# A change to a kernel

A Trainium2 kernel in raw Bass. Each change is traced through the code before it is run; then its result is given, and at the end why.

## The inputs

The reference program's inputs, by name, type and shape:

~~~text
x: float32 [1250, 512]
src: int32 [41250]
dst: int32 [41250]
edge_attr_20: float32 [41250, 20]
edge_attr_3: float32 [41250, 3]
edge_weight: float32 [41250]
L0_gnn_W_in2f_s: float32 [128, 128]
L0_gnn_W_in2f_v: float32 [128, 128]
L0_gnn_Wf1: float32 [20, 128]
L0_gnn_bf1: float32 [128]
L0_gnn_Wf2: float32 [128, 768]
L0_gnn_bf2: float32 [768]
L0_gnn_W1_s: float32 [256, 128]
L0_gnn_W1_v: float32 [256, 128]
L0_gnn_W2_s: float32 [128, 128]
L0_gnn_W2_v: float32 [128, 128]
L0_ffn_Wg: float32 [512, 8]
L0_ffn_W1: float32 [8, 512, 1024]
L0_ffn_b1: float32 [8, 1024]
L0_ffn_W2: float32 [8, 1024, 512]
L0_ffn_b2: float32 [8, 512]
~~~

## The kernel

This version passes the check below. Parts that the changes do not touch are left out, as marked.

~~~python
import math
from contextlib import ExitStack
import numpy as np
import concourse.bass as bass
from concourse import mybir
from concourse.alu_op_type import AluOpType as ALU
F32 = mybir.dt.float32
I32 = mybir.dt.int32
BF16 = mybir.dt.bfloat16
F16 = mybir.dt.float16
ACT = mybir.ActivationFunctionType
AX = mybir.AxisListType
P = 128
NODES, HID, FDIM, EDGES, RBF = 1250, 512, 128, 41250, 20
BLOCKS = 10
BP = NODES // BLOCKS
BUCKETS = 20
WIDE = 64
NCOLS = -(-EDGES // P)
PADDED = NCOLS * P
# ... lines 21 to 28 stand in the diff
def by_scalar(n):
    return n % 9 % 2 == 1
def by_pool(n):
    return n >= 8 * BESIDE and n % 9 in (4, 8)
OFFERED = [n for n in range(NCOLS) if by_pool(n)]
TURNS = [n for n in range(NCOLS) if by_scalar(n)]
POSITIVE = len(TURNS)
LEAST = 46
FRACTION = 7
SIGN = 256
# ... lines 39 to 44 stand in the diff
GRING = 6
PRING = 4
SRING = 3
SUM_BANKS = (0, 1, 7)
BODIES = QUADS // RING
REC = 32
PARTS = 4
R_W, R_VEC, R_LOCAL, R_DST = 20, 21, 24, 25
MAGIC = 12582912.0
INVALID = 64.0
EPS = 1e-5
LOG2 = math.log(2.0)
Y0 = 1.0 / math.sqrt(4.0 * math.pi)
Y1 = math.sqrt(3.0 / (4.0 * math.pi))
EXPERTS, FFN = 8, 1024
CAP = max(NODES * 2 // EXPERTS, 1)
RCH = 3
ROWS = (128, 120, 64)
ROW_AT = (0, 128, 248)
HTAIL = ROWS[2]
HALVES = 2
RANKS = CAP + HTAIL
HK, FK = HID // P, FFN // P
SEARCH, UNROLL = 15, 5
TOK = 6
W_A, W_Q, W_D, W_B = range(4)
P_A, P_D, P_Q, P_B, PRODS = 0, 1, 4, 5, 8
SUM_A, SUM_D0, SUM_C0, SUM_B = 0, 1, 4, 7
SUMS = 8 * BP
class Chain:
    def __init__(self, eng, sem, n=0):
        self.eng, self.sem, self.n = eng, sem, n
    def add(self, ins):
        self.n += 1
        ins.then_inc(self.sem, 1)
    def wait(self):
        self.eng.wait_ge(self.sem, self.n)
    def __call__(self, ins):
        self.add(ins)
        self.wait()
def hold(eng, semaphore, value, passed):
    eng.wait_ge(semaphore, value)
    eng.sem_inc(passed, 1)
def build(nc, x, src, rec_in, w_s, w_v, wf1, bf1, wf2, bf2, w1s, w1v, w2s, w2v,
          wg, wu, bu, wd, bd, out):
    ctx = ExitStack()
    with ctx:
        def sb(name, shape, dtype=F32):
            return ctx.enter_context(nc.sbuf_tensor(name, shape, dtype))
        def sem(name):
            return ctx.enter_context(nc.semaphore(name))
        table_d = nc.dram_tensor("table_d", [NODES, HID], F32, kind="Internal").ap()
# ... lines 97 to 105 left out
        sums = region_s[:, 0:BUCKETS * HID]
        sums_t = region_u[:, 0:BLOCKS * SUMS]
        x1 = region_x[0:BP, :].rearrange("p (t h) -> p t h", t=BLOCKS)
        def by_bucket(flat):
            return flat.rearrange("p (b j) -> p b j", b=BUCKETS)
        masks = region_x[:, 0:BUCKETS * NCOLS // 2].bitcast(BF16)
        at_planes = BUCKETS * NCOLS // 2
        planes = region_x[:, at_planes:at_planes + PLANES * NCOLS].rearrange("p (k j) -> p k j", k=PLANES)
        target, local, bucket, bad = (planes[:, k, :] for k in range(PLANES))
        scan = region_r[:, 0:BUCKETS * NCOLS]
        at_slots = OH_RING * TILES // 2
# ... lines 117 to 120 left out
        gath = sb("gath", [P, GRING, HID])
        prod = sb("prod", [P, PRING, PRODS, FDIM])
        squares = prod[:, 2:4, :, :].rearrange("p a b c -> p (a b c)")[:, 0:4 * NCOLS].rearrange("p (k j) -> p k j", k=4)
        oneh = sb("oneh", [P, PRING, 4, WIDE])
        recs = sb("recs", [P, RING, QUAD, REC])
        rec_t = sb("rec_t", [P, RING, P])
        h_t = sb("h_t", [P, RING, QUAD * P])
        soft = sb("soft", [P, 2, QUAD * P])
# ... lines 129 to 134 left out
        parts = [h_flat[:, k * TILES:(k + 1) * TILES] for k in range(2)]
        cnt, before, total, off, ends, tiles, upto, base, row_at = (
            h_flat[:, k * BUCKETS:(k + 1) * BUCKETS] for k in range(9))
        at_map = 9 * BUCKETS
        bucket_le = h_flat[:, at_map:at_map + TCOLS * BUCKETS].rearrange("p (k b) -> p k b", k=TCOLS)
# ... lines 140 to 143 left out
        iota_i = sb("iota_i", [P, TILES], I32)
# ... lines 145 to 150 left out
        wf1_sb = sb("wf1_sb", [P, QUAD, FDIM])
# ... lines 152 to 174 left out
        inv_i = sb("inv_i", [P, TILES], I32)
# ... lines 176 to 184 left out
        ps_c = PS[:, 5, 0:2 * BUCKETS]
        ps_inv = PS[:, 1, 0:TILES]
# ... lines 187 to 196 left out
        pool_passed = sem("pool_passed")
# ... lines 198 to 234 left out
        recs_in = [sem(f"recs_in{r}") for r in range(RING)]
        rows_in = [sem(f"rows_in{g}") for g in range(GRING)]
        rec_t_ready = sem("rec_t_ready")
# ... lines 238 to 245 left out
        prod_ready = sem("prod_ready")
# ... lines 247 to 291 left out
        prod_f = prod[:, :, :, :].rearrange("p a b c -> p (a b c)")
# ... lines 293 to 336 left out
        with nc.Block() as block:
            @block.sync
            def _(sp):
# ... lines 340 to 342 left out
                for to, of in ((w_in[:, 0, :], w_s), (w_in[:, 1, :], w_v),
                               *((wf1_sb[k * REC:k * REC + RBF, k, :], wf1) for k in range(QUAD)),
                               (wf2_raw, wf2[:, 0:4 * FDIM]),
                               (bf2_raw, bf2.rearrange("(a n) -> a n", a=1)[:, 0:4 * FDIM].to_broadcast(
# ... lines 347 to 365 left out
                sp.dma_start(by_bucket(sums), c_rep[:, :].unsqueeze(1).to_broadcast([P, BUCKETS, HID])).then_inc(s_zero, 16)
                sp.dma_start(bu_raw[:, :], bu.rearrange("e (k f) -> (e k) f", f=P)).then_inc(s_bu, 16)
                for t in range(0, BLOCKS, 2):
                    sp.wait_ge(prod_ready, 8 * QUAD + 2 * QUAD * t)
                    sp.dma_start(x1[:, t:t + 2, :], x.rearrange("(p t) h -> p t h", t=BLOCKS)[:, t:t + 2, :]
                                 ).then_inc(s_x1, 16)
                for part in range(2 * PARTS):
                    sp.wait_ge(prod_ready, (32 + 3 * part) * QUAD)
                    (load_up, load_down)[part // PARTS](sp, 1, 1, part % PARTS)
            @block.gpsimd
            def _(pool):
                link = Chain(pool, s_pool)
                nc.gpsimd.iota(iota_i[:, :], pattern=[[1, TILES]], base=0, channel_multiplier=0).then_inc(s_const, 1)
# ... lines 379 to 399 left out
                def directions():
# ... lines 401 to 408 left out
                    link(nc.gpsimd.tensor_tensor(vec, vec, out_.unsqueeze(2).to_broadcast([P, NCOLS, 3]), ALU.mult))
# ... lines 410 to 412 left out
                def weights():
                    pool.wait_ge(s_small, 16 * (11 + QUAD))
# ... lines 415 to 417 left out
                    def by_parts(out_, raw):
                        for to, at, f in ((W_A, 0, Y0), (W_Q, half, Y1), (W_B, 1, Y1 / math.sqrt(3.0)),
                                          (W_D, half + 1, Y0)):
                            link(nc.gpsimd.tensor_scalar(out_[:, to, :], raw[:, at:at + half - 1:2], f, None, ALU.mult))
                    by_parts(wf2_sb, wf2_raw)
                    by_parts(crow, bf2_raw)
                    link(nc.gpsimd.tensor_scalar(b1col[:, 1:2], b1col[:, 0:1], -1.0, None, ALU.mult))
                    link(nc.gpsimd.tensor_scalar(b1col[:, 2:3], b1col[:, 0:1], LOG2, None, ALU.subtract))
                    link(nc.gpsimd.tensor_scalar(b1rep[:, :], ones[:, 0:96], b1col[:, 2:3], None, ALU.mult))
                    link(nc.gpsimd.tensor_scalar(w2s_x[:, EXPERTS:], w2_sb[:, 0, :], 1.0 / math.sqrt(FDIM), None, ALU.mult))
                    link(nc.gpsimd.tensor_scalar(w2v_g[:, 0:FDIM], w2_sb[:, 1, :],
                                                 1.0 / math.sqrt(FDIM * 2 * FDIM), None, ALU.mult))
                    link(nc.gpsimd.memset(c_sb[:, :], 0.0))
                    link(nc.gpsimd.memset(ones_c[:, :], 1.0))
                    pool.sem_inc(s_cps, 1)
                def split_constants():
                    pool.wait_ge(s_cps, 3)
                    link(nc.gpsimd.tensor_tensor(crow, crow, c_raw.rearrange("p (k f) -> p k f", k=4), ALU.add))
                    for n in range(3):
                        link(nc.gpsimd.tensor_copy(cpart, crow))
                        link(nc.gpsimd.tensor_copy(c_sb[32 * n:32 * n + 1, :],
                                                   cpart[32 * n:32 * n + 1].rearrange("p k f -> p (k f)")))
                        link(nc.gpsimd.tensor_tensor(crow, crow, cpart, ALU.subtract))
                    pool.sem_inc(s_wready, 1)
                weights()
                lengths()
                directions()
                split_constants()
                def offered_one_hots():
                    pool.wait_ge(i_name, 1)
                    for n in OFFERED:
                        j = column(n)
                        pool.wait_ge(i_done, n - OH_RING + 1)
                        nc.gpsimd.tensor_scalar(slot_oh[:, n % OH_RING, :], iota_h[:, 0:P], bucket[:, j:j + 1],
                                                name[:, j:j + 1], ALU.is_equal, ALU.mult).then_inc(i_hot, 1)
                offered_one_hots()
                pool.wait_ge(s_table, 16 * (BLOCKS // 2))
                def gather_record(t):
                    q, k = t // QUAD, t % QUAD
                    if q >= RING:
                        hold(pool, prod_ready, t - RING * QUAD + 1, pool_passed)
                        pool.wait_ge(ohy_ready, t - RING * QUAD + 1)
                    nc.gpsimd.indirect_dma_start(
                        out=recs[:, q % RING, k, :], out_offset=None, in_=rec_d,
                        in_offset=bass.IndirectOffsetOnAxis(ap=inv_i[:, t:t + 1], axis=0)).then_inc(recs_in[q % RING], 16)
# ... lines 463 to 469 stand in the diff
                        out=gath[:, t % GRING, :], out_offset=None, in_=table_d,
                        in_offset=bass.IndirectOffsetOnAxis(
                            ap=recs[:, q % RING, k, R_DST:R_DST + 1].bitcast(I32), axis=0)).then_inc(rows_in[t % GRING], 16)
                pool.wait_ge(s_recd, 32)
                hold(pool, i_ready, 1, pool_passed)
# ... lines 475 to 482 stand in the diff
            def _(act):
                def evacuate_x(t):
                    act.wait_ge(s_xt, t + 1)
                    nc.scalar.copy(prod[:, t % 2, 0:4, 0:BP],
                                   PS[:, 2 + t % 2, 0:4 * BP].rearrange("p (k n) -> p k n", k=4)).then_inc(s_xte, 1)
                def evacuate_table(t):
                    act.wait_ge(s_tab, t + 1)
                    nc.scalar.copy(tab_sb[0:BP, t, :], PS[0:BP, 6 + t % 2, :]).then_inc(s_tabe, 1)
                def distance(m):
                    j = column(TURNS[m])
                    if m == 0:
                        act.wait_ge(i_name, 1)
                    if m >= FAR:
                        act.wait_ge(i_slot, m - FAR + 1)
                    nc.scalar.activation(far[:, m % FAR, :], iota_h[:, 0:P], ACT.Abs, bias=bucket[:, j:j + 1],
                                         scale=-1.0).then_inc(i_far, 1)
                def slot_one_hot(m):
                    n = TURNS[m]
                    j = column(n)
                    act.wait_ge(i_far, m + 1)
                    if n >= OH_RING:
                        act.wait_ge(i_done, n - OH_RING + 1)
                    nc.scalar.activation(slot_oh[:, n % OH_RING, :], far[:, m % FAR, :], ACT.Relu, bias=name[:, j:j + 1],
                                         scale=minus_name[:, j:j + 1]).then_inc(i_slot, 1)
                def slot_columns(first, last):
                    turns = range(scalars_until(first), scalars_until(last))
                    for m in turns:
                        distance(m)
                        if m > turns[0]:
                            slot_one_hot(m - 1)
                    slot_one_hot(turns[-1])
                act.wait_ge(s_x, 16)
                for t in range(BLOCKS):
                    nc.scalar.activation(tab_sb[0:BP, t, :], x_sb[0:BP, t, :], ACT.Copy, scale=-1.0 / HID,
                                         accum_out=x_stat[0:BP, 0, t:t + 1]).then_inc(s_mean, 1)
                for t in range(BLOCKS):
                    act.wait_ge(s_mean, t + 1)
                    nc.scalar.activation(tab_sb[0:BP, t, :], x_sb[0:BP, t, :], ACT.Square, bias=x_stat[0:BP, 0, t:t + 1],
                                         accum_out=x_stat[0:BP, 1, t:t + 1]).then_inc(s_mean, 1)
                act.wait_ge(s_var, 1)
                nc.scalar.activation(rstd[0:BP, 1, :], rstd[0:BP, 0, :], ACT.Sqrt).then_inc(s_rt, 1)
                act.wait_ge(s_norm, 1)
                for t in range(BLOCKS):
# ... lines 526 to 534 left out
                        nc.scalar.activation(squares[:, 0, :], squares[:, 3, :], ACT.Sqrt).then_inc(s_rt, 1)
                    slot_columns(BESIDE * t, BESIDE * t + BESIDE // 2)
                    evacuate_table(t)
                    if t + 2 < BLOCKS:
                        evacuate_x(t + 2)
                    slot_columns(BESIDE * t + BESIDE // 2, BESIDE * (t + 1))
                slot_columns(BESIDE * BLOCKS, NCOLS)
                nc.scalar.preload_act_table_set("natural_log_exp_and_others")
                act.wait_ge(s_wready, 2)
                act.wait_ge(s_cps, 4)
                act.wait_ge(s_zero, 16)
                nc.scalar.copy(c_rep[:, :], ps_d).then_inc(s_cps, 1)
                act.wait_ge(i_done, NCOLS)
                act.wait_ge(s_fold, 1)
                nc.scalar.copy(w_t.rearrange("p k f -> p (k f)"), ps_fold).then_inc(s_folded, 1)
                act.wait_ge(s_fold, 2)
                nc.scalar.copy(fold[:, FDIM:FDIM + 5 * EXPERTS], ps_fold[:, 0:5 * EXPERTS]).then_inc(s_folded, 1)
                act.wait_ge(s_fold, 3)
                for n in range(2):
                    at = n * (FDIM + 3 * EXPERTS)
                    nc.scalar.copy(w12[:, n, :, EXPERTS:],
                                   ps_fold[:, at:at + FDIM].unsqueeze(1).to_broadcast([P, 3, FDIM]))
                    nc.scalar.copy(w12[:, n, :, 0:EXPERTS],
                                   ps_fold[:, at + FDIM:at + FDIM + 3 * EXPERTS].rearrange("p (i e) -> p i e", i=3)
                                   ).then_inc(s_folded, 1)
                act.wait_ge(s_folded, 4)
                def size_of_z(q):
                    act.wait_ge(m1_done, q + 1)
                    nc.scalar.activation(soft[:, 0, :], ps_h, ACT.Abs, bias=b1col[:, 0:1]).then_inc(soft_chain, 1)
                def exp_of_z(q):
                    act.wait_ge(soft_chain, 2 * q + 1)
                    nc.scalar.activation(soft[:, 0, :], soft[:, 0, :], ACT.Exp, scale=-1.0).then_inc(soft_chain, 1)
                def log_of_z(q, first=False):
                    act.wait_ge(soft_chain, 2 * q + 2)
                    if not first:
                        act.wait_ge(h_ready, q)
                    nc.scalar.activation(soft[:, 1, :], soft[:, 0, :], ACT.Ln, bias=1.0).then_inc(ln_ready, 1)
                def scaled_one_hots(t, r, k, slot):
                    act.wait_ge(oh_ready, t + 1)
                    for i in range(3):
                        last = nc.scalar.activation(oneh[:, slot, 1 + i, :], oneh[:, slot, 0, :], ACT.Copy,
                                                    scale=recs[:, r, k, R_VEC + i:R_VEC + i + 1])
                    last.then_inc(ohy_ready, 1)
                def seed(t, slot):
                    act.wait_ge(prod_ready, t - PRING + 1)
# ... lines 580 to 598 stand in the diff
                for r in range(RING):
                    step(r, r, first=r == 0)
                with act.Fori(1, BODIES) as i:
                    for r in range(RING):
                        step(i * RING + r, r)
                for q in range(BODIES * RING, QUADS):
                    step(q, q % RING, left=QUADS - 1 - q)
            @block.vector
            def _(dve):
                link = Chain(dve, s_v)
                def newton_rsqrt(out_, v, root, tmp):
                    link(nc.vector.reciprocal(out_, root))
                    link(nc.vector.tensor_tensor(tmp, out_, out_, ALU.mult))
                    link(nc.vector.tensor_tensor(tmp, tmp, v, ALU.mult))
                    link(nc.vector.tensor_scalar(tmp, tmp, -0.5, 1.5, ALU.mult, ALU.add))
                    link(nc.vector.tensor_tensor(out_, out_, tmp, ALU.mult))
                def rounded(out_, in_, scale, shift):
                    link(nc.vector.tensor_scalar(out_, in_, scale, shift, ALU.mult, ALU.add))
                    link(nc.vector.tensor_scalar(out_, out_, MAGIC, None, ALU.add))
                    link(nc.vector.tensor_scalar(out_, out_, MAGIC, None, ALU.subtract))
                tail = slice(NCOLS - TAIL, NCOLS)
                def count_edges():
                    link(nc.vector.tensor_copy(target, src_i))
                    rounded(local, target, 1.0 / BUCKETS, -0.475)
                    link(nc.vector.scalar_tensor_tensor(out=bucket, in0=local, scalar=-float(BUCKETS), in1=target,
                                                        op0=ALU.mult, op1=ALU.add))
                    link(nc.vector.tensor_scalar(bad[:, tail], target[:, tail], NODES - 0.5, INVALID, ALU.is_ge, ALU.mult))
                    link(nc.vector.tensor_tensor(bucket[:, tail], bucket[:, tail], bad[:, tail], ALU.add))
                    for b in range(BUCKETS):
                        link.add(nc.vector.tensor_scalar(by_bucket(masks)[:, b, :], bucket, float(b), None, ALU.is_equal))
                    link.wait()
                    link(nc.vector.tensor_tensor_scan(scan, masks, masks, 0.0, ALU.add, ALU.bypass))
                    link(nc.vector.tensor_copy(ends, by_bucket(scan)[:, :, NCOLS - 1]))
                    link.add(nc.vector.tensor_copy(cnt[:, 0:1], ends[:, 0:1]))
                    link.add(nc.vector.tensor_tensor(cnt[:, 1:], ends[:, 1:], ends[:, :-1], ALU.subtract))
                    link.wait()
                    dve.sem_inc(s_tot, 1)
                def place_buckets():
                    dve.wait_ge(s_base, 1)
                    link(nc.vector.tensor_copy(h_flat[:, BUCKETS:3 * BUCKETS], ps_c))
                    rounded(tiles, total, 1.0 / P, 0.498)
                    link(nc.vector.tensor_tensor_scan(upto, tiles, tiles, 0.0, ALU.add, ALU.bypass))
                    link(nc.vector.tensor_tensor(base, upto, tiles, ALU.subtract))
# ... lines 642 to 645 left out
                def pick_places():
                    at = by_bucket(scan)
                    for b in range(BUCKETS):
# ... lines 649 to 670 left out
                def map_tiles():
                    link(nc.vector.tensor_copy(tile_f[:, 0], tile_i[:, :]))
                    link(nc.vector.tensor_tensor(bucket_le, tile_f[:, 0].unsqueeze(2).to_broadcast([P, TCOLS, BUCKETS]),
                                                 upto.unsqueeze(1).to_broadcast([P, TCOLS, BUCKETS]), ALU.is_ge))
                    link(nc.vector.tensor_reduce(tile_f[:, 1], bucket_le, AX.X, ALU.add))
                    link(nc.vector.tensor_scalar(tile_f[:, 1], tile_f[:, 1], BUCKETS - 1.0, float(HID), ALU.min, ALU.mult))
                    dve.sem_inc(s_map, 1)
                def node_logits():
                    def over_experts(column):
                        return column.unsqueeze(2).to_broadcast([BP, BLOCKS, EXPERTS])
                    link(nc.vector.tensor_tensor(base_lg[:, :, :], ps_lg, over_experts(rstd[0:BP, 1, :]), ALU.mult))
                    dve.wait_ge(s_folded, 2)
                    link(nc.vector.tensor_tensor(mean_lg[:, :, :], cs[0:BP].unsqueeze(1).to_broadcast([BP, BLOCKS, EXPERTS]),
                                                 over_experts(x_stat[0:BP, 0, :]), ALU.mult))
                    link(nc.vector.tensor_tensor(base_lg[:, :, :], base_lg[:, :, :], mean_lg[:, :, :], ALU.subtract))
                def column_one_hots(n):
# ... lines 687 to 689 left out
                    last = nc.vector.tensor_scalar(tile_oh[:, slot, :], iota_h[:, 0:TILES], target[:, j:j + 1], None,
                                                   ALU.is_equal)
                    if not by_scalar(n) and not by_pool(n):
                        last = nc.vector.tensor_scalar(slot_oh[:, slot, :], iota_h[:, 0:P], bucket[:, j:j + 1],
                                                       name[:, j:j + 1], ALU.is_equal, ALU.mult)
                    last.then_inc(i_oh, 1)
                def read_names():
                    part, at = parts[0].bitcast(I32), parts[1].bitcast(I32)
                    bits = ps_inv.bitcast(I32)
                    link(nc.vector.tensor_scalar(part, bits, 23 - FRACTION, (1 << FRACTION) - 1, ALU.logical_shift_right,
                                                 ALU.bitwise_and))
                    link(nc.vector.tensor_scalar(at, bits, 23, None, ALU.logical_shift_right))
                    link(nc.vector.scalar_tensor_tensor(out=parts[0], in0=part, scalar=float(NCOLS), in1=at,
                                                        op0=ALU.mult, op1=ALU.add))
                    link(nc.vector.tensor_scalar(parts[1], at, float(SIGN), float(POSITIVE - SIGN), ALU.is_ge, ALU.mult))
                    link(nc.vector.tensor_tensor(parts[0], parts[0], parts[1], ALU.add))
                    link(nc.vector.tensor_scalar(inv_i[:, :], parts[0], 1.0 - LEAST, 0.0, ALU.add, ALU.max))
                link(nc.vector.memset(wf1_sb[:, :, :], 0.0))
                dve.sem_inc(s_wready, 1)
                dve.wait_ge(s_src, 16)
                count_edges()
                dve.sem_inc(s_local, 1)
                dve.wait_ge(s_const, 8)
                link(nc.vector.tensor_copy(iota_f[:, :], iota_i[:, 0:WIDE]))
                link(nc.vector.tensor_scalar(name_i, name_i, 23 - FRACTION, None, ALU.logical_shift_left))
                link(nc.vector.tensor_copy(iota_h[:, 0:TILES], iota_i[:, :]))
                node_variance()
                place_buckets()
                node_scales()
                pick_places()
                split_places()
                map_tiles()
                for j in range(NCOLS):
                    column_one_hots(j)
                    if j == 3 * BESIDE:
                        dve.wait_ge(s_rt, 2)
                        nc.vector.reciprocal(squares[:, 1, :], squares[:, 0, :]).then_inc(s_recip, 1)
                dve.wait_ge(s_mapped, 1)
                link(nc.vector.tensor_copy(map_i[:, :], PS[0:1, 4, 0:TCOLS * P]))
                dve.wait_ge(i_done, NCOLS)
                read_names()
                dve.sem_inc(i_ready, 1)
                dve.wait_ge(s_zero, 16)
                node_logits()
                def hidden(q, r):
# ... lines 735 to 746 stand in the diff
                                            rec[:, R_W:R_W + 1], ALU.is_equal, ALU.mult).then_inc(oh_ready, 1)
                def products(t, r, k, slot, body):
                    g, turn = (QUAD * r + k) % GRING, (QUAD * r + k) // GRING
                    s, v = gath[:, g, 0:FDIM], gath[:, g, FDIM:].rearrange("p (i f) -> p i f", i=3)
                    w = ps_w[slot].rearrange("p (k f) -> p k f", k=4)
                    dve.wait_ge(rows_in[g], body * 32 + 16 * turn + 16)
# ... lines 753 to 763 stand in the diff
                    if not first:
                        dve.wait_ge(flushed, t)
                    block = sums[:, bass.ds(at, HID)]
                    nc.vector.tensor_tensor(block, block, PS[:, bank, :], ALU.add).then_inc(flushed, 1)
                def flush_of(q, r, k, first=False):
# ... lines 769 to 791 stand in the diff
                transpose_records(0, 0)
                hidden(0, 0)
                transpose_records(1, 0)
                for r in range(RING):
                    step(r, r, 0, first=r == 0)
                with dve.Fori(1, BODIES) as i:
                    for r in range(RING):
# ... lines 799 to 805 stand in the diff
                pe.wait_ge(s_tot, 1)
                nc.tensor.matmul(ps_c[:, 0:BUCKETS], lower[:, :], cnt, start=True, stop=True)
                nc.tensor.matmul(ps_c[:, BUCKETS:2 * BUCKETS], ones[:, :], cnt, start=False, stop=True,
                                 skip_group_check=True).then_inc(s_base, 1)
                for b in range(BUCKETS):
                    pe.wait_ge(s_pick, b + 1)
                    last = nc.tensor.matmul(ps_place, ident[:, :], by_bucket(scan)[:, b, :], start=b == 0,
                                            stop=b == BUCKETS - 1)
                last.then_inc(s_place, 1)
                def transpose_x(t):
                    pe.wait_ge(s_xn, t + 1)
                    if t >= 2:
                        pe.wait_ge(s_xte, t - 1)
                    for k in range(4):
                        cols = x_sb[0:BP, t, 0:FDIM] if k == 0 else x_sb[0:BP, t, FDIM + k - 1:HID:3]
                        last = nc.tensor.transpose(PS[:, 2 + t % 2, k * BP:(k + 1) * BP], cols, ident[0:BP, 0:BP])
                    last.then_inc(s_xt, 1)
                def table_block(t):
                    pe.wait_ge(s_xte, t + 1)
                    pe.wait_ge(i_name, 1)
                    for k in range(4):
                        nc.tensor.matmul(ps_lg[:, t, :], prod[:, t % 2, k, 0:BP], wg_sb[:, k, :], start=k == 0, stop=k == 3,
                                         skip_group_check=True)
                    if t >= 2:
                        pe.wait_ge(s_tabe, t - 1)
                    for k in range(4):
                        last = nc.tensor.matmul(PS[0:BP, 6 + t % 2, k * FDIM:(k + 1) * FDIM],
                                                prod[:, t % 2, k, 0:BP], w_in[:, min(k, 1), :],
                                                start=k == 0, stop=k == 3, skip_group_check=True)
                    last.then_inc(s_tab, 1)
                def add_column(n):
                    slot = n % OH_RING
                    pe.wait_ge(i_oh, n + 1)
                    if by_scalar(n):
                        pe.wait_ge(i_slot, scalars_until(n) + 1)
                    if by_pool(n):
                        pe.wait_ge(i_hot, OFFERED.index(n) + 1)
                    nc.tensor.matmul(ps_inv, slot_oh[:, slot, :], tile_oh[:, slot, :], start=n == 0, stop=n == NCOLS - 1
                                     ).then_inc(i_done, 1)
                transpose_x(0)
                transpose_x(1)
                pe.wait_ge(s_cps, 1)
                nc.tensor.matmul(ps_d[0:96, :], b1rep[:, :], wf2_sb[:, :, :].rearrange("p k f -> p (k f)"),
                                 start=True, stop=True).then_inc(s_cps, 1)
# ... lines 850 to 875 left out
                                     start=True, stop=True)
                    for k in range(4):
                        nc.tensor.matmul(ps_fold[:, 3 * EXPERTS:4 * EXPERTS], ones[:, :], wg_sb[:, k, :], start=False,
                                         stop=k == 3, skip_group_check=True)
                    nc.tensor.matmul(ps_fold[:, 4 * EXPERTS:5 * EXPERTS], w_t[:, 2, :], wg_sb[:, 0, :], start=False,
                                     stop=True, skip_group_check=True).then_inc(s_fold, 1)
                    pe.wait_ge(s_folded, 2)
                    for n in range(2):
                        at = n * (FDIM + 3 * EXPERTS)
                        last = nc.tensor.matmul(ps_fold[:, at:at + FDIM + 3 * EXPERTS], w_t[:, n, :], w2v_g,
                                                start=n == 0, stop=True, skip_group_check=True)
                    last.then_inc(s_fold, 1)
                fold_weights()
                def first_layer(q, r):
                    pe.wait_ge(rec_t_ready, q + 1)
                    for k in range(QUAD):
                        to = ps_h.rearrange("p (k g e) -> p k g e", k=QUAD, g=QUAD)[:, :, k, :]
                        last = nc.tensor.matmul(to, wf1_sb[:, k, :], rec_t[:, r, :],
                                                start=k == 0, stop=k == QUAD - 1, skip_group_check=True)
                    last.then_inc(m1_done, 1)
                def second_layer(q, r, k, slot):
                    pe.wait_ge(h_ready, q + 1)
                    pe.wait_ge(seeded, QUAD * q + k + 1)
                    nc.tensor.matmul(ps_w[slot], h_t[:, r, k * P:(k + 1) * P],
                                     wf2_sb[:, :, :].rearrange("p k f -> p (k f)"),
                                     start=False, stop=True, skip_group_check=True).then_inc(w_ready, 1)
                def sum_tile(t, slot, bank, first=False):
                    pe.wait_ge(prod_ready, t + 1)
                    pe.wait_ge(ohy_ready, t + 1)
                    if not first:
                        pe.wait_ge(flushed, t - SRING + 1)
                    def plain(half):
                        return nc.tensor.matmul(
                            PS[0:WIDE, bank, half * 2 * FDIM:(half + 1) * 2 * FDIM], oneh[:, slot, 0, :],
                            prod[:, slot, 2 * half:2 * half + 2, :].rearrange("p k f -> p (k f)"),
                            start=half == 0, stop=half == 1, skip_group_check=True)
                    def scaled(i):
                        to = PS[WIDE:P, bank, :].rearrange("p (k f) -> p k f", k=4)[:, i:4:3 - i, :]
                        return nc.tensor.matmul(to, oneh[:, slot, 1 + i, :],
                                                prod[:, slot, P_Q:P_B + i + 1:1 + i, :],
                                                start=i == 0, stop=i == 2, skip_group_check=True)
                    scaled(0)
                    plain(0)
                    scaled(1)
# ... lines 920 to 930 stand in the diff
                for r in range(RING):
                    step(r, r, 0)
                with pe.Fori(1, BODIES) as i:
                    for r in range(RING):
                        step(i * RING + r, r, i)
                for q in range(BODIES * RING, QUADS):
                    step(q, q % RING, q // RING, left=QUADS - 1 - q)
        def take_sums(copy, b, bank):
            n = -(-(NODES - b) // BUCKETS)
            at = b % BLOCKS * SUMS
            to = sums_t[:, at:at + SUMS].rearrange("p (g k n) -> p g k n", g=2, k=4)[:, :, :, b // BLOCKS:b // BLOCKS + 2 * n - 1:2]
            return copy(to, PS[:, bank, :].rearrange("p (k g n) -> p g k n", k=4, g=2)[:, :, :, 0:n])
        with nc.Block() as block:
            @block.sync
            def _(sp):
                for part in range(2 * PARTS):
                    sp.wait_ge(n_c, -(-(part + 1) * FFN // SUMS))
                    (load_up, load_down)[part // PARTS](sp, 0, 0, part % PARTS)
                sp.wait_ge(n_x1, BLOCKS)
                sp.dma_start(out.rearrange("(p t) h -> p t h", t=BLOCKS), x1).then_inc(s_out0, 16)
                sp.wait_ge(n_xn, BLOCKS)
                sp.dma_start(xn_d.rearrange("(p t) h -> p t h", t=BLOCKS), xn).then_inc(s_xnd, 16)
            @block.gpsimd
            def _(pool):
                nc.gpsimd.iota(tok_i[:, 0, :], pattern=[[0, BLOCKS]], base=0, channel_multiplier=1).then_inc(g_tok, 1)
                nc.gpsimd.iota(tok_i[:, 1, :], pattern=[[1, BLOCKS]], base=0, channel_multiplier=0).then_inc(g_tok, 1)
                link = Chain(pool, g_tok, 2)
                link(nc.gpsimd.memset(tok[:, :, :, :], 0.0))
                for k in range(2):
                    link(nc.gpsimd.tensor_copy(tok[:, :, :, k], tok_i[:, k, :].unsqueeze(1).to_broadcast(
                        [BP, EXPERTS, BLOCKS])))
                pool.wait_ge(g_pr, 2)
                link(nc.gpsimd.tensor_copy(rest[:, :, :], probs[:, :, :].rearrange("p t e -> p e t")))
                for k in range(2, 5):
                    link(nc.gpsimd.tensor_copy(tok[:, :, :, k], rest[:, :, :]))
                    if k < 4:
                        link(nc.gpsimd.tensor_tensor(rest[:, :, :], rest[:, :, :], tok[:, :, :, k], ALU.subtract))
                pool.sem_inc(g_list, 1)
            @block.scalar
            def _(act):
                def scalar_part(t):
                    z = PS[:, 2 + t % 2, 0:BP]
                    act.wait_ge(n_b, t + 1)
# ... lines 974 to 1005 left out
            def _(dve):
                link = Chain(dve, s_v2)
                def over_experts(column):
                    return column.unsqueeze(2).to_broadcast([BP, BLOCKS, EXPERTS])
# ... lines 1010 to 1032 left out
                link(nc.vector.tensor_copy(rsel[:, :].rearrange("k (t e) -> k t e", e=EXPERTS),
                                           ident[0:EXPERTS, 0:EXPERTS].unsqueeze(1).to_broadcast(
# ... lines 1035 to 1045 left out
                link(nc.vector.tensor_tensor(mean_lg[:, :, :], cs[0:BP].unsqueeze(1).to_broadcast([BP, BLOCKS, EXPERTS]),
# ... lines 1047 to 1067 left out
                link(nc.vector.tensor_tensor(probs[:, :, :], probs[:, :, :], red[:, 1, :].unsqueeze(2).to_broadcast(
# ... lines 1069 to 1076 left out
                def search_step(i):
                    nc.vector.tensor_tensor(cand[:, 0, :], thr[:, :].to_broadcast([GE, 4]), adds,
# ... lines 1079 to 1184 left out
        with nc.Block() as block:
            @block.sync
            def _(sp):
                def biases(e, slot):
                    sp.dma_start(bd_sb[:, slot, :], bd[bass.ds(e, 1), :].to_broadcast([P, HID])).then_inc(w_bd[slot], 16)
                    for n in range(HALVES):
                        sp.dma_start(bd_half[n * HTAIL:(n + 1) * HTAIL, slot, :],
                                     bd[bass.ds(e, 1), n * HID // 2:(n + 1) * HID // 2].to_broadcast([HTAIL, HID // 2])
# ... lines 1193 to 1207 left out
            def _(pool):
# ... lines 1209 to 1211 left out
                def gather(e, slot):
                    pool.wait_ge(f_tx, 4 * e + 4)
                    hold(pool, l_idx, e + 1, pool_passed)
# ... lines 1215 to 1219 left out
                def add_rows(e, slot):
                    for c in range(RCH):
                        hold(pool, f_y, RCH * e + c + 1 + 6, pool_passed)
# ... lines 1223 to 1266 left out
            def _(dve):
# ... lines 1268 to 1295 left out
                def biased(e, slot, body):
                    dve.wait_ge(w_bd[slot], 16 * (1 + HALVES) * body + 16 * (1 + HALVES))
# ... lines 1298 to 1321 left out
            def _(pe):
# ... lines 1323 to 1325 left out
                def transpose_rows(e, slot, body, k):
                    if k == 0:
                        for c in range(RCH):
                            pe.wait_ge(f_rows[slot][c], 16 * body + 16)
# ... lines 1330 to 1344 left out
                def layer_one(e, slot, body, ahead):
                    pe.wait_ge(w_up[slot], 16 * PARTS * body + 16 * PARTS)
# ... lines 1347 to 1355 left out
                def layer_two(e, slot, body):
                    pe.wait_ge(w_dn[slot], 16 * PARTS * body + 16 * PARTS)
# ... lines 1358 to 1372 left out
                def expert(e, slot, body, ahead, listed=True):
                    layer_one(e, slot, body, ahead)
                    if listed:
                        list_of(e + 2)
                    layer_two(e, slot, body)
# ... lines 1378 to 1386 left out
def kernel(x, src, dst, edge_attr_20, edge_attr_3, edge_weight, L0_gnn_W_in2f_s, L0_gnn_W_in2f_v,
# ... lines 1388 to 1392 left out
    rec_in[:EDGES, 0:RBF] = np.asarray(edge_attr_20)
    rec_in[:EDGES, R_W] = np.asarray(edge_weight)
    rec_in[:EDGES, R_VEC:R_VEC + 3] = np.asarray(edge_attr_3)
    rec_in[EDGES:, R_VEC:R_VEC + 3] = 1.0
    rec_in[:EDGES, R_DST] = np.asarray(dst).astype(np.int32).view(np.float32)
    rec_in = rec_in.reshape(NCOLS, P, REC).transpose(1, 0, 2)
    targets = np.full(PADDED, 4000, np.int32)
    targets[:EDGES] = np.asarray(src)
# ... lines 1401 to 1414 left out
~~~

## The check

Each version is built for the chip and then run in the instruction-level simulator with its race detector on. The run must end, and the outputs must be finite and agree with the reference within bounds. A version can fail by a data race, a semaphore race, a deadlock, NaN or inf, wrong values, a read of memory that it has not written, or a refusal by the build. The simulator fills memory that was never written with NaN and refuses most reads of bytes that still belong to an earlier tile.

## Change 1, to the kernel above

~~~diff
--- before.py
+++ after.py
@@ -21,8 +21,10 @@
 TAIL = -(-(PADDED - EDGES) // P)
 PLANES = 4
 QUAD = 4
-TILES = -(-((EDGES + BUCKETS * (P - 1)) // P) // QUAD) * QUAD
+USED = (EDGES + BUCKETS * (P - 1)) // P
+TILES = -(-USED // QUAD) * QUAD
 QUADS = TILES // QUAD
+LAST = USED - QUAD * (QUADS - 1)
 TCOLS = -(-TILES // P)
 OH_RING = 32
 BESIDE = 12
@@ -39,6 +41,8 @@
 FAR = 4
 def scalars_until(n):
     return sum(by_scalar(c) for c in range(n))
+def tiles_of(left):
+    return QUAD if left >= 1 else LAST
 def column(n):
     return scalars_until(n) if by_scalar(n) else POSITIVE + n - scalars_until(n)
 RING = 3
@@ -463,7 +467,7 @@
                 def gather_source(t):
                     q, k = t // QUAD, t % QUAD
                     if k == 0:
-                        hold(pool, recs_in[q % RING], 16 * QUAD * (q // RING + 1), pool_passed)
+                        hold(pool, recs_in[q % RING], 16 * QUAD * (q // RING) + 16 * tiles_of(QUADS - 1 - q), pool_passed)
                     if t >= GRING:
                         hold(pool, s_done, 2 * (t - GRING + 1), pool_passed)
                     nc.gpsimd.indirect_dma_start(
@@ -475,8 +479,8 @@
                 pool.wait_ge(s_wready, 2)
                 for t in range(GRING):
                     gather_record(t)
-                for t in range(TILES):
-                    if t + GRING < TILES:
+                for t in range(USED):
+                    if t + GRING < USED:
                         gather_record(t + GRING)
                     gather_source(t)
             @block.scalar
@@ -580,19 +584,21 @@
                     nc.scalar.copy(ps_w[slot], c_rep[:, :]).then_inc(seeded, 1)
                 def step(q, r, left=2, first=False):
                     nxt, t = (r + 1) % RING, QUAD * q + QUAD
-                    if not first:
+                    n = tiles_of(left)
+                    if not first and n == QUAD:
                         seed(t - 1, 3)
-                    for k in range(3):
+                    for k in range(min(n, 3)):
                         scaled_one_hots(t - QUAD + k, r, k, k)
                     if left >= 1:
                         seed(t, 0)
-                    scaled_one_hots(t - 1, r, 3, 3)
+                    if n == QUAD:
+                        scaled_one_hots(t - 1, r, 3, 3)
                     if left >= 1:
                         size_of_z(q + 1)
                         exp_of_z(q + 1)
                         log_of_z(q + 1)
-                        seed(t + 1, 1)
-                        seed(t + 2, 2)
+                        for k in range(1, min(tiles_of(left - 1), 3)):
+                            seed(t + k, k)
                 size_of_z(0)
                 exp_of_z(0)
                 log_of_z(0, first=True)
@@ -735,12 +741,12 @@
                     dve.wait_ge(ln_ready, q + 1)
                     nc.vector.scalar_tensor_tensor(out=h_t[:, r, :], in0=ps_h, scalar=b1col[:, 1:2],
                                                    in1=soft[:, 1, :], op0=ALU.max, op1=ALU.add).then_inc(h_ready, 1)
-                def transpose_records(r, body):
-                    dve.wait_ge(recs_in[r], 16 * QUAD * body + 16 * QUAD)
+                def transpose_records(r, body, n=QUAD):
+                    dve.wait_ge(recs_in[r], 16 * QUAD * body + 16 * n)
                     nc.vector.transpose(rec_t[:, r, :], recs[:, r].rearrange("p k c -> p (k c)")).then_inc(rec_t_ready, 1)
-                def one_hot(t, r, k, slot, body, first=False):
+                def one_hot(t, r, k, slot, body, first=False, n=QUAD):
                     rec = recs[:, r, k, :]
-                    dve.wait_ge(recs_in[r], 16 * QUAD * body + 16 * QUAD)
+                    dve.wait_ge(recs_in[r], 16 * QUAD * body + 16 * n)
                     if not first:
                         dve.wait_ge(s_done, 2 * t - 2 * PRING + 2)
                     nc.vector.tensor_scalar(oneh[:, slot, 0, :], iota_f[:, :], rec[:, R_LOCAL:R_LOCAL + 1],
@@ -753,11 +759,10 @@
                     dve.wait_ge(w_ready, t + 1)
                     nc.vector.tensor_tensor(prod[:, slot, P_A:P_Q + 1:P_Q - P_A, :], w[:, W_A:W_Q + 1, :],
                                             s.unsqueeze(1).to_broadcast([P, 2, FDIM]), ALU.mult)
-                    nc.vector.tensor_tensor(prod[:, slot, P_D:P_D + 3, :],
-                                            w[:, W_D:W_D + 1, :].to_broadcast([P, 3, FDIM]), v, ALU.mult)
-                    nc.vector.tensor_tensor(prod[:, slot, P_B:P_B + 3, :],
-                                            w[:, W_B:W_B + 1, :].to_broadcast([P, 3, FDIM]), v, ALU.mult
-                                            ).then_inc(prod_ready, 1)
+                    nc.vector.tensor_tensor(
+                        prod[:, slot, :, :].rearrange("p (g k) f -> p g k f", g=2)[:, :, 1:4, :],
+                        w[:, W_D:W_B + 1, :].unsqueeze(2).to_broadcast([P, 2, 3, FDIM]),
+                        v.unsqueeze(1).to_broadcast([P, 2, 3, FDIM]), ALU.mult).then_inc(prod_ready, 1)
                 def flush(t, bank, first=False):
                     at = dve.value_load(map_i[0:1, bass.ds(t, 1)], min_val=0, max_val=(BUCKETS - 1) * HID)
                     dve.wait_ge(s_done, 2 * t + 2)
@@ -769,23 +774,27 @@
                     flush(QUAD * q + k, SUM_BANKS[(QUAD * r + k) % SRING], first=first)
                 def step(q, r, body, left=2, first=False):
                     nxt, nbody, t = (r + 1) % RING, body + (r + 1) // RING, QUAD * q
+                    here, then = tiles_of(left), tiles_of(left - 1)
                     products(t, r, 0, 0, body)
                     if not first:
                         flush_of(q - 1, (r - 1) % RING, 3)
-                    one_hot(t + 3, r, 3, 3, body, first=first)
-                    for k in range(1, QUAD):
+                    if here == QUAD:
+                        one_hot(t + 3, r, 3, 3, body, first=first)
+                    for k in range(1, here):
                         products(t + k, r, k, k, body)
                     flush_of(q, r, 0, first=first)
                     if left >= 1:
-                        one_hot(t + QUAD, nxt, 0, 0, nbody)
+                        one_hot(t + QUAD, nxt, 0, 0, nbody, n=then)
                         hidden(q + 1, nxt)
+                    if here < QUAD:
+                        return
                     flush_of(q, r, 1)
                     if left >= 1:
-                        one_hot(t + QUAD + 1, nxt, 1, 1, nbody)
+                        one_hot(t + QUAD + 1, nxt, 1, 1, nbody, n=then)
                     if left >= 2:
-                        transpose_records((r + 2) % RING, body + (r + 2) // RING)
+                        transpose_records((r + 2) % RING, body + (r + 2) // RING, n=tiles_of(left - 2))
                     flush_of(q, r, 2)
-                    if left >= 1:
+                    if left >= 1 and then == QUAD:
                         one_hot(t + QUAD + 2, nxt, 2, 2, nbody)
                 for k in range(3):
                     one_hot(k, 0, k, k, 0, first=True)
@@ -799,7 +808,7 @@
                         step(i * RING + r, r, i)
                 for q in range(BODIES * RING, QUADS):
                     step(q, q % RING, q // RING, left=QUADS - 1 - q)
-                flush_of(QUADS - 1, (QUADS - 1) % RING, 3)
+                flush_of(QUADS - 1, (QUADS - 1) % RING, LAST - 1)
             @block.tensor
             def _(pe):
                 pe.wait_ge(s_const, 8)
@@ -920,11 +929,12 @@
                     plain(1).then_inc(s_done, 1)
                     scaled(2).then_inc(s_done, 1)
                 def step(q, r, body, left=2):
-                    for k in range(QUAD):
+                    here = tiles_of(left)
+                    for k in range(here):
                         second_layer(q, r, k, k)
                         if k == 2 and left >= 1:
                             first_layer(q + 1, (r + 1) % RING)
-                    for k in range(QUAD):
+                    for k in range(here):
                         sum_tile(QUAD * q + k, k, SUM_BANKS[(QUAD * r + k) % SRING],
                                  first=isinstance(q, int) and q == 0 and k < SRING)
                 first_layer(0, 0)
~~~

### Trace

1. Hunks in order.
 - Constants: `USED`, `TILES`, `LAST`.
 - `tiles_of(left)`.
 - `gather_source`: threshold on `recs_in`.
 - Pool loops end at `USED`.
 - Scalar `step`: seeds and `ohy_ready` for the last quad.
 - `transpose_records` and `one_hot`: new `n`, which alters their `recs_in` thresholds.
 - `products`: two multiplies merged, writing `prod` planes 1-3 and 5-7.
 - Vector `step`: `here`, `then`, an early return, and `n=` arguments.
 - Final `flush_of` index.
 - Tensor `step`: `range(here)`.

2. Constants. EDGES + 20·127 = 43790, so `USED` = 342, `TILES` = 344, `QUADS` = 86 and `LAST` = 342 − 340 = 2. With RING = 3, BODIES = 28. Quads 0-2 are the prologue, `Fori(1, 28)` covers 3-83, and 84 and 85 follow with left = 1 and 0. Can 342 tiles hold every bucket? The sum of ceil(c/128) is at most floor((41250 + 20·127)/128) = 342. Yes.

3. Pool. Records 0-5 are issued first, then record t+6 before source t, up to record 341. Quad 85 uses `recs_in[1]`: 28 full quads give 1792, plus 32, which is 1824. The hold asks for 64·28 + 16·tiles_of(0) = 1824. For every q < 85, left ≥ 1 gives the old full count. `QUADS - 1 - q` is the real distance here, so this hunk is exact.

4. Scalar. In step 84, `seed(339, 3)`, `seed(340, 0)`, then range(1, min(tiles_of(0), 3)) = {1} gives `seed(341, 1)`. Step 85 skips its seed and makes one-hots 340 and 341. Totals are seeded 342 and ohy_ready 342. In the loop, left = 2 gives tiles_of(1) = 4, hence seeds t+1 and t+2 as before. The tensor engine's last `seeded` and `ohy_ready` waits want 342. Counts meet.

5. Merged product. `prod[:, slot]` viewed as (g=2, k=4)[1:4] is planes 1, 2, 3 and 5, 6, 7, equal to P_D..P_D+2 and P_B..P_B+2. `w[:, W_D:W_B + 1]` is planes 2 and 3, repeated three times; `v` is repeated twice. All three shapes are [P, 2, 3, 128], three free dimensions. One input is in PSUM (`ps_w`) and the other in SBUF, within the one-PSUM-input rule of the Trainium skill's PSUM page. `prod_ready` still rises once per tile, on the last of the in-order vector writes. The values are the same.

6. Vector end. Step 84 (left 1): one-hots 340 and 341 wait on 64·28 + 32 = 1824, and one-hot 342 is skipped because `then` = 2. Step 85: products 340, flush 339, product 341, flush 340, return; then `flush_of(85, 1, 1)` flushes 341. The sum banks agree: QUAD·1 + 1 = 5 gives `SUM_BANKS[2]` on both engines. Prod_ready reaches 342, above the sync engine's last threshold of 212. No deadlock at the tail.

7. Stale slots. For quad 85 `nc.vector.transpose` reads all of `recs[:, 1]`, where k = 2, 3 still hold quad 82. These are written, finite bytes, and h columns of tiles 2 and 3 are never multiplied. Nothing unwritten is read there.

8. Does `left` mean the true distance everywhere in vector `step`? The signature is `left=2`, and the prologue calls `step(r, r, 0, first=r == 0)` and the printed `with dve.Fori(1, BODIES)` loop use that default. There `then` = tiles_of(1) = 4, which is right. But the new line is `transpose_records((r + 2) % RING, body + (r + 2) // RING, n=tiles_of(left - 2))`, and tiles_of(0) = LAST = 2. So every default step, not only q = 83, waits for `16 * QUAD * body + 16 * 2`.

9. First trip, q = 0: the transpose is of quad 2, with `wait_ge(recs_in[2], 32)`. Records 8, 9, 10 and 11 each add 16 to `recs_in[2]`, total 64. The pool issues them before sources 2, 3, 4 and 5, with no `prod_ready` hold since q < RING, so all four may be in flight together on this one semaphore. Middle trip, q = 30 (body 10, r 0): quad 32, threshold 64·10 + 32 = 672 of 704. Last default trip, q = 83: quad 85, 1824, the only one where 32 is the whole of the issue.

10. Does another wait order records 10 and 11 before the transpose in step 0? Vector has waited on `recs_in[0]` and `recs_in[1]` at 64, and on `rows_in` for sources 0-3. Source 3 is issued after record 9. Record 10 precedes source 4, whose rows are awaited only in step 1. `s_done` waits in `flush` concern tiles 0 and 1. The full wait for quad 2 comes in step 1's `one_hot` with `n=then` = 4, after the transpose. Nothing closes it.

11. Which class comes first? The transpose reads all four k of `recs[:, 2]`, so the gather writes of k = 2, 3 are unordered with that read: a data race. Before that read stands the wait itself. The DMA page of the Trainium skill says DMAs on one queue are not ordered in completion, and that two in flight sharing a semaphore let one fill another's count. So, unless another wait already covers records 8 and 9, 32 can be reached by increments of any of the four gathers: a wait that different increments can meet. The previous threshold of 64 was the total and unambiguous, as is the pool's hold.

12. Practical timing probably lets all four land before the transpose, so wrong numbers are less likely than a detector report. The wait is executed ahead of the racy read, which puts the semaphore race first, if completions are treated as unordered. Were they treated as in order, the unordered read of `recs` would be reported instead.

13. Forecast: failure at the vector engine's `recs_in[2] >= 32` wait in step 0, as a semaphore race, with the data race on `recs` a close second. The tail counts and the merged multiply hold.

Verdict before the run: it fails with a semaphore race (chance of passing: 7 in 100).

### Result

The version failed with a data race.

~~~text
RaceCondition: Single-core race (core 0)
READ(recs) without proper synchronization with prior op WRITE(recs) that updates recs_in2 to 48, but this READ only waited on recs_in2 >= 32. The prior op is SDMA packets on SWDGE queue 0 (qPoolDynamic) engines 0,1,2,3,4,5,6,7,8,9,10,11,12,13,14,15 (#14 on engine 0).
Prior Instruction I-366 :  PL DMACopy out=[dt.float32@recs_set+320:[[384, 128], [1, 32]]] in=[dt.float32@rec_d_set:[[32, 41345], [1, 32]], dt.int32@inv_i_set+10:[[344, 128], [1, 1]], R[Pool_last_index_364]] queue=qPoolDynamic mode=Copy oob_is_err=True cce_op=AluOpType.bypass single_packet=False ant_dge_precooked=False  update:S[recs_in2]+=16
Current Instruction I-6284 : DVE StreamTranspose wait:S[recs_in2]>=32 out=[dt.float32@rec_t_set+256:[[384, 128], [1, 128]]] in=[dt.float32@recs_set+256:[[384, 128], [1, 128]]]  update:S[rec_t_ready]++1
~~~

## Trying a fix

Step 9 found it: the READ is step 0's transpose of quad 2, waiting `recs_in2 >= 32`; the WRITE is record 10, at recs+320 (slot 2, k = 2), whose 16 makes 48. The repair must keep 64 there, yet 1824 at q = 83, so the vector loop's last body is unrolled.

~~~diff
--- before.py
+++ after.py
@@ -773,5 +773,5 @@
                 def flush_of(q, r, k, first=False):
                     flush(QUAD * q + k, SUM_BANKS[(QUAD * r + k) % SRING], first=first)
-                def step(q, r, body, left=2, first=False):
+                def step(q, r, body, left=3, first=False):
                     nxt, nbody, t = (r + 1) % RING, body + (r + 1) // RING, QUAD * q
                     here, then = tiles_of(left), tiles_of(left - 1)
@@ -804,8 +804,8 @@
                 for r in range(RING):
                     step(r, r, 0, first=r == 0)
-                with dve.Fori(1, BODIES) as i:
+                with dve.Fori(1, BODIES - 1) as i:
                     for r in range(RING):
                         step(i * RING + r, r, i)
-                for q in range(BODIES * RING, QUADS):
+                for q in range((BODIES - 1) * RING, QUADS):
                     step(q, q % RING, q // RING, left=QUADS - 1 - q)
                 flush_of(QUADS - 1, (QUADS - 1) % RING, LAST - 1)
~~~

Default steps now give `tiles_of(1)` = 4, so quads 2 to 82 are transposed after full counts. Quads 81 to 85 run with left 4 to 0; q = 83 alone asks for 64·28 + 32 = 1824, the full total. No step is lost or repeated. Remaining risks are register use by twelve more unrolled `value_load` calls, left-out code that expects 344 tiles, and a fault hidden in the tail. A pass is likely. Chance of passing: 83 in 100.

The patched version passed the check.

The pass confirms that waiting for the full count in the default steps ends the reported race and leaves no deadlock; the patched version was not run on a chip. It cures the fault and keeps every hunk of the change, giving up one trip of the vector loop for unrolled code. "q = 83 alone asks for 64·28 + 32 = 1824" holds among the transposes, but one-hots 340 and 341 in step 84 wait for it too. The forecast's mention of left-out code was a guess.

## Why change 1 failed

The deciding rule is on the Trainium skill's DMA page: only the full increment of a DMA shows that its data landed, so, unless something else orders them, an instruction must come after waits that count every gather whose bytes it reads. Before the change the threshold counted all four gathers of the quad. A chip could transpose missing or stale records, so harm is possible there too (not run).

The trace in hindsight. Steps 8 to 10 reached the exact instruction, threshold and uncovered gathers. Steps 12 and 13 chose the wrong class: "which puts the semaphore race first, if completions are treated as unordered". That condition was assumed, not shown.

The message gives the gather of record 10 a fixed value of the semaphore and objects to the read, not to the count. That does not make the count sound on a chip: it leaves out two of the four gathers whose records the transpose reads.

The printed code already gave the safer ranking. The transpose reads four records while its threshold pays for two, so two writes are unordered even with in-order completion. The semaphore race needs the further assumption; the data race does not. Step 12 mentioned this case and still ranked it second.

The patched version has neither fault at this wait: its threshold is all the increments on that semaphore up to and including that quad's. The counts in steps 2 to 6 hold.

To carry over. When a default argument meaning "far from the end" starts to select a tail count, evaluate every expression such as `tiles_of(left - 2)` at that default, and compare the threshold with all the DMAs whose bytes are read. If the shortfall exists even with in-order completion, and other waits already cover the gathers that the threshold does count, rank the data race above a semaphore race that needs unordered completion.
